# A change to a kernel

A Trainium2 kernel in Tile. Each change is traced through the code before it is run; then its result is given, and at the end why.

## The kernel

This version passes the check below. Parts that the changes do not touch are left out, as marked.

~~~python
from contextlib import ExitStack
from functools import partial
import concourse.bass as bass
import concourse.tile as tile
from concourse import mybir
from concourse._compat import with_exitstack
from concourse.masks import make_identity
F32 = mybir.dt.float32
BF16 = mybir.dt.bfloat16
I32 = mybir.dt.int32
AF = mybir.ActivationFunctionType
OP = mybir.AluOpType
AX = mybir.AxisListType
ET = mybir.EngineType
PSUM = bass.MemoryType.PSUM
DRAM = bass.MemoryType.DRAM
P = 128
BIG = 1.0e30
# ... lines 19 to 23 left out
BINS, TOP = 48, 44
CH = 13
@with_exitstack
def gnn_moe_kernel(ctx: ExitStack, tc: tile.TileContext, a: dict, out: bass.AP):
    nc = tc.nc
    x, src, dst = a["x"], a["src"], a["dst"]
    N, D = x.shape
    NE = src.shape[0]
    H, C = a["L0_gnn_attn_l"].shape
    NT = (N + P - 1) // P
    NFULL = N // P
    NTAIL = N - NFULL * P
    NR = (NE + P - 1) // P
    NCK = 7
    SB = EB // 3
    assert D == H * C == 2 * P and NCK * P >= NR + 2 * EB and NT <= P
    keep = ctx.enter_context(tc.tile_pool(name="keep", bufs=1))
    whole = tc.tile_pool(name="whole", bufs=1)
    feats = whole.__enter__()
    dram = ctx.enter_context(tc.tile_pool(name="dram", bufs=1, space=DRAM))
    x_all = feats.tile([P, NT, D], F32, name="x_all")
# ... lines 45 to 50 left out
    ident = keep.tile([P, P], F32, name="ident")
# ... lines 52 to 68 left out
    up_d = dram.tile([NCK * P, P], F32, name="up_d")
# ... lines 70 to 75 left out
    fast = keep.tile([P, 1], F32, name="fast")
    n_gen = keep.tile([1, 1], I32, name="n_gen")
    heads = keep.tile([P, NCK], F32, name="heads")
    pos = keep.tile([P, 1], F32, name="posn")
    nc.gpsimd.iota(pos, pattern=[[0, 1]], base=0, channel_multiplier=1,
                   allow_small_or_imprecise_dtypes=True)
    ones = keep.tile([P, P], F32, name="ones")
# ... lines 83 to 89 stand in the diff
        hi_i = ep.tile([P, NCK], I32, name="hi_i")
        nc.vector.tensor_copy(hi_i, first)
        nc.vector.tensor_single_scalar(hi_i, hi_i, 7, op=OP.arith_shift_right)
        hi = ep.tile([P, NCK], F32, name="hi")
        nc.vector.tensor_copy(hi, hi_i)
        lo = ep.tile([P, NCK], F32, name="lo")
        nc.vector.scalar_tensor_tensor(lo, hi, -float(P), first, op0=OP.mult, op1=OP.add)
        ph = small()
# ... lines 98 to 109 left out
        nc.vector.tensor_tensor_scan(run[:, 1:], hist, zero, 0.0, OP.add, OP.add)
        pc = small()
        nc.tensor.matmul(pc[:, :NT], before, hist, start=True, stop=False)
        nc.tensor.matmul(pc[:, :NT], ones, run[:, :NT], start=False, stop=True)
        at = ep.tile([P, 2, NT + 1], F32, name="at")
        nc.vector.memset(at[:, 0, NT:], float(NE // P))
        nc.vector.memset(at[:, 1, NT:], float(NE % P))
# ... lines 117 to 129 stand in the diff
        below = ep.tile([P, 1], F32, name="below")
        nc.vector.tensor_scalar_add(below, pos, -1.0)
        nc.vector.tensor_scalar(shift, iota_f, below, None, op0=OP.is_equal)
        wrap = ep.tile([P, P], F32, name="wrap")
        nc.vector.tensor_scalar(wrap, iota_f, float(P - 1), None, op0=OP.is_equal)
        is0 = ep.tile([P, 1], F32, name="is0")
        nc.vector.tensor_single_scalar(is0, pos, 0.0, op=OP.is_equal)
# ... lines 137 to 158 left out
        cum = ep.tile([P, NT + 1, BINS], BF16, name="cum_k")
# ... lines 160 to 172 left out
        rank = ep.tile([P, NT], F32, name="rank_n")
        for g in range(0, NT, 7):
# ... lines 175 to 179 left out
            pl = ep.tile(sv, F32, name="place", bufs=2)
            nc.vector.tensor_add(pl, pw, tot[:, 1:2, :].to_broadcast(sv))
            nc.vector.tensor_mul(pl, pl, hot[:, g : g + 7, :])
            nc.vector.tensor_reduce(rank[:, g : g + 7], pl, AX.X, OP.add)
        rank_i = ep.tile([P, NT], I32, name="rank_i")
        nc.vector.tensor_copy(rank_i, rank)
        def put(t):
            i = nc.gpsimd.indirect_dma_start(
                out=meta_d[:, :], out_offset=bass.IndirectOffsetOnAxis(ap=rank_i[:, t : t + 1], axis=0),
                in_=meta[:, t, :], in_offset=None,
# ... lines 190 to 196 stand in the diff
        nc.vector.tensor_copy(node_s, ms[:, :, 0])
        nc.vector.tensor_copy(node_i, ms[:, :, 0])
# ... lines 199 to 208 left out
    def room(ep, ps, bad):
# ... lines 210 to 219 left out
        nc.vector.tensor_reduce(bad[:, 1:2], caps, AX.X, OP.max)
        pb = ps.tile([P, 512], F32, name="order_ps", bufs=1)
        nc.tensor.matmul(pb[:, :2], ones, bad, start=True, stop=True)
        nc.vector.tensor_reduce(fast, pb[:, :2], AX.X, OP.add)
        nc.vector.tensor_single_scalar(fast, fast, 0.0, op=OP.is_equal)
# ... lines 225 to 231 stand in the diff
            nc.gpsimd.memset(r, pad)
            full, part = NE // P, NE % P
            last = full // P
            nc.scalar.dma_start(
                r[:, 0:last, :], v[0 : last * P * P].rearrange("(c p e) -> p c e", p=P, e=P)
            )
            rest = full - last * P
# ... lines 239 to 241 left out
            if part:
                nc.scalar.dma_start(
                    r[rest : rest + 1, last, :part],
                    v[full * P : NE].rearrange("(p e) -> p e", p=1),
# ... lines 246 to 248 left out
            f = ep.tile([P, NCK, P], F32, name=f"rows_f_{name}")
            nc.vector.tensor_copy(f, r)
# ... lines 251 to 262 stand in the diff
        nc.gpsimd.iota(up, pattern=[[P, NCK]], base=1, channel_multiplier=1,
                       allow_small_or_imprecise_dtypes=True)
# ... lines 265 to 274 stand in the diff
        for c in range(NCK):
            hit = ep.tile([P, NT], F32, name="hit", bufs=2)
            nc.vector.tensor_scalar(hit, w_lo, dmax[:, c : c + 1], None, op0=OP.is_le)
            nc.vector.scalar_tensor_tensor(hit, w_hi, dmin[:, c : c + 1], hit, op0=OP.is_ge, op1=OP.mult)
# ... lines 279 to 285 stand in the diff
        ext = ep.tile([NT, 2], F32, name="ext")
        nc.vector.tensor_reduce(ext, red, AX.X, OP.max)
        nc.vector.tensor_scalar(ext[:, 1:2], ext[:, 1:2], -1.0, float(NCK * P), op0=OP.mult, op1=OP.add)
        nc.vector.tensor_tensor(ext[:, 1:2], ext[:, 1:2], ext[:, 0:1], OP.min)
        pr = eps_p.tile([1, 2, NT], F32, name="pr", bufs=1)
        for i in range(2):
            nc.tensor.transpose(pr[:, i, :], ext[:, i : i + 1], ident[:NT, :NT])
# ... lines 293 to 301 stand in the diff
        va = ep.tile([125, NW], I32, name="va")
        nc.scalar.dma_start(va, dst.rearrange("(p e) -> p e", e=NW))
        vb = ep.tile([125, NW], I32, name="vb")
        nc.gpsimd.memset(vb, N)
        nc.scalar.dma_start(vb[:124, :], dst[1 : 1 + 124 * NW].rearrange("(p e) -> p e", e=NW))
        nc.scalar.dma_start(vb[124:125, : NW - 1], dst[1 + 124 * NW : NE].rearrange("(p e) -> p e", p=1))
# ... lines 308 to 322 stand in the diff
        nc.vector.tensor_scalar(xn, x_all[:, t, :], mean, rstd, op0=OP.subtract, op1=OP.mult)
        pT = psum.tile([P, 2, P], F32, name="ln_pT")
        for k in range(2):
            nc.tensor.transpose(pT[:, k, :], xn[:, k * P : (k + 1) * P], ident)
        nc.scalar.copy(xT, pT)
# ... lines 328 to 343 left out
    def project(psum, xT, we):
        ph = psum.tile([P, D + 2 * H], F32, name="proj")
# ... lines 346 to 351 left out
    def gnn0():
        W0 = D + H
        t0_d = dram.tile([NT * P, W0], F32, name="t0_d")
        a0_d = dram.tile([NT * P, H], F32, name="a0_d")
        with tc.tile_pool(name="g0", bufs=2) as pool, tc.tile_pool(name="g0w", bufs=1) as wp, \
                tc.tile_pool(name="g0p", bufs=2, space=PSUM) as psum:
            we = gat_weight(wp, a["L0_gnn_weight"], (a["L0_gnn_attn_r"], a["L0_gnn_attn_l"]))
            for g, n in groups:
                mv, rs = ln_stats(pool, x_all[:, g : g + n, :], n)
                hb = pool.tile([P, n, D + 2 * H], F32, name="hb")
                for i in range(n):
                    xT = pool.tile([P, 2, P], F32, name="xT", bufs=3)
                    ln_transposed(pool, psum, g + i, mv[:, i, 0:1], rs[:, i : i + 1], xT)
                    ph = project(psum, xT, we)
                    nc.scalar.copy(hb[:, i, :], ph)
                r = slice(g * P, (g + n) * P)
                nc.sync.dma_start(t0_d[r, :].rearrange("(t p) d -> p t d", p=P), hb[:, :, :W0])
                nc.sync.dma_start(a0_d[r, :].rearrange("(t p) d -> p t d", p=P), hb[:, :, W0:])
        return t0_d, a0_d
# ... lines 371 to 376 left out
        steps = []
# ... lines 378 to 381 left out
    def heads0(pool, q):
        n = q["n"]
        q["s"] = s = pool.tile([P, n, H], F32, name="s")
        nc.vector.tensor_add(s, q["al"], q["gt"][:, :, D:])
        nc.vector.scalar_tensor_tensor(s, s, 0.01, s, op0=OP.mult, op1=OP.max)
        q["m"] = m = pool.tile([P, n], F32, name="m")
        nc.vector.tensor_reduce(m, s, AX.X, OP.max)
        nc.vector.tensor_sub(s, s, m[:, :, None].to_broadcast([P, n, H]))
        nc.scalar.activation(s, s, AF.Exp)
# ... lines 391 to 410 left out
    NB = 256
    NTB = NB // P
    REG = NT * P + NB
    RW = D + 8
    C_WD, C_W1, C_E0, C_TOK, C_S, C_R = D, D + 1, D + 2, D + 3, D + 4, D + 5
    class Routed:
        def __init__(self, name, n_e, b_cols, keep_pool, ids, own=False):
# ... lines 418 to 421 left out
            self.parts = dram.tile([2 * self.part, D], F32, name=f"{name}_parts")
            self.table = dram.tile([n_e * REG + NB, RW], F32, name=f"{name}_rows")
            kp = keep_pool
            rank = kp.tile([P, n_e], F32, name="rank")
            nc.gpsimd.iota(rank, pattern=[[-1, n_e]], base=n_e, channel_multiplier=0,
                           allow_small_or_imprecise_dtypes=True)
            reg = kp.tile([P, n_e], F32, name="reg")
            nc.gpsimd.iota(reg, pattern=[[REG, n_e]], base=0, channel_multiplier=0,
                           allow_small_or_imprecise_dtypes=True)
            eid = kp.tile([P, n_e], F32, name="eid")
            nc.gpsimd.iota(eid, pattern=[[1, n_e]], base=0, channel_multiplier=0,
                           allow_small_or_imprecise_dtypes=True)
            valid = kp.tile([P, 1], F32, name="valid")
# ... lines 435 to 441 stand in the diff
            self.full = kp.tile([P, n_e], F32, name="full")
            nc.vector.memset(self.full, 0.0)
            self.end = kp.tile([P, n_e], F32, name="end")
# ... lines 445 to 452 stand in the diff
                nc.vector.tensor_scalar_add(self.null[:, i, C_TOK : C_TOK + 1], pos, float(NT * P + i * P))
            nc.sync.dma_start(
                self.table[self.null_row : self.null_row + NB, :].rearrange("(t p) d -> p t d", p=P), self.null
# ... lines 456 to 466 left out
        def choose(self, pool, g, n, rw, sc, pad):
            n_e = self.n_e
            shape = [P, n, n_e]
            rank_b = self.rank[:, None, :].to_broadcast(shape)
            hots = pool.tile([P, 2, n, n_e], F32, name="hots")
            tops = pool.tile([P, 2, n], F32, name="tops")
            firsts = pool.tile([P, 2, n], F32, name="firsts")
            for i in range(2):
                nc.vector.tensor_reduce(tops[:, i, :], sc, AX.X, OP.max)
                hot = hots[:, i]
                nc.vector.tensor_tensor(hot, sc, tops[:, i, :, None].to_broadcast(shape), OP.is_equal)
                nc.vector.tensor_mul(hot, hot, rank_b)
                nc.vector.tensor_reduce(firsts[:, i, :], hot, AX.X, OP.max)
                nc.vector.tensor_tensor(hot, rank_b, firsts[:, i, :, None].to_broadcast(shape), OP.is_equal)
                if i == 0:
                    nc.vector.scalar_tensor_tensor(sc, hot, -BIG, sc, op0=OP.mult, op1=OP.add)
            w2 = pool.tile([P, n], F32, name="w2")
            nc.vector.tensor_sub(w2, tops[:, 1, :], tops[:, 0, :])
            nc.scalar.activation(w2, w2, AF.Exp)
            nc.vector.tensor_copy(rw[:, :, C_E0], firsts[:, 0, :])
            nc.vector.tensor_copy(rw[:, :, C_TOK], self.ids[:, g : g + n])
            took = pool.tile(shape, F32, name="took")
            nc.vector.tensor_add(took, hots[:, 0], hots[:, 1])
            if pad:
                nc.vector.tensor_scalar_mul(took[:, n - 1, :], took[:, n - 1, :], self.valid)
            cum = pool.tile([P, n + 1, n_e], F32, name="cum")
            nc.vector.memset(cum[:, 0, :], 0.0)
# ... lines 494 to 503 stand in the diff
            n, n_e, rw, w2, hots, pp = st["n"], self.n_e, st["rw"], st["w2"], st["hots"], st["pp"]
            shape = [P, n, n_e]
            w1 = pool.tile([P, n], F32, name="w1")
            nc.vector.tensor_scalar_add(w1, w2, 1.0)
            nc.vector.reciprocal(w1, w1)
            nc.vector.tensor_mul(w2, w2, w1)
            nc.vector.tensor_sub(rw[:, :, C_WD], w1, w2)
            nc.vector.tensor_copy(rw[:, :, C_W1], w2)
            base = pool.tile([P, n_e], F32, name="base")
            nc.vector.tensor_add(base, self.cnt, self.reg)
            at = pool.tile(shape, F32, name="at")
            nc.vector.tensor_add(at, pp.rearrange("p (t e) -> p t e", e=n_e), base[:, None, :].to_broadcast(shape))
            nc.vector.tensor_mul(hots, hots, at[:, None, :, :].to_broadcast([P, 2, n, n_e]))
            slot_f = pool.tile([P, 2, n], F32, name="slot_f")
# ... lines 518 to 523 stand in the diff
                np_ = NTAIL if pad and i == n - 1 else P
                put = nc.gpsimd.indirect_dma_start(
                    out=self.table[:, :],
                    out_offset=bass.IndirectOffsetOnAxis(ap=slot[:np_, c, i : i + 1], axis=0),
                    in_=rw[:np_, i, :], in_offset=None,
                )
                self.apart(put, "puts")
                tc.add_to_no_dep_group(f"{self.name}puts", put.ins)
            return [partial(one, i, c) for i in range(n) for c in range(2)]
        def nulls(self):
            for e in range(self.n_e):
                r = nc.values_load(self.ends_i[0:1, e : e + 1], engines=[ET.SP], min_val=0,
                                   max_val=self.n_e * REG - NB)
# ... lines 537 to 548 stand in the diff
                self.ends_i = pool.tile([1, n_e], I32, name="ends_i")
                nc.vector.tensor_copy(self.ends_i, ends)
# ... lines 551 to 586 stand in the diff
        def expert(self, li, j):
            return nc.values_load(li[0:1, 0, j : j + 1], engines=[ET.SP], min_val=0, max_val=self.n_e - 1)
        def fetch(self, pool, li, j, out_bias):
            e = self.expert(li, j)
            r = nc.values_load(li[0:1, 1, j : j + 1], engines=[ET.SP], min_val=0, max_val=self.null_row)
            xr = pool.tile([P, NTB, RW], F32, name="xr", bufs=4)
            nc.sync.dma_start(xr, self.table[bass.ds(r, NB), :].rearrange("(t p) d -> p t d", p=P))
# ... lines 594 to 598 left out
        def turned(self, pool, psum, xn):
            pT = psum.tile([P, 2, NB], F32, name="pT", bufs=1 if self.own else 2)
# ... lines 601 to 619 left out
            y = pool.tile([P, D], F32, name="by", bufs=4 if self.own else 8)
# ... lines 621 to 627 left out
        def send(self, y, tok):
            put = nc.gpsimd.indirect_dma_start(
# ... lines 630 to 634 left out
        def due(self, n_rows, last):
            return self.n_blocks if last else max(0, -(-(2 * n_rows - self.n_e * (NB - 1)) // NB))
    def ffn0(t0_d, a0_d, metas, order_pool):
        NX = a["L0_ffn_expert_w1"].shape[0]
        RH = a["L0_ffn_router_w1"].shape[1]
        with tc.tile_pool(name="f0", bufs=1) as fp, tc.tile_pool(name="f0r", bufs=2) as rp, \
                tc.tile_pool(name="f0w", bufs=4) as wp, tc.tile_pool(name="f0h", bufs=2) as hp, \
                tc.tile_pool(name="g0b", bufs=2) as gp:
            bc = fp.tile([P, NX, 4], F32, name="b12c")
            with tc.tile_pool(name="f0cp", bufs=1, space=PSUM) as psum:
# ... lines 645 to 651 left out
            rw2 = fp.tile([P, NX], F32, name="rw2")
            nc.scalar.dma_start(rw2, a["L0_ffn_router_w2"])
            rb2 = fp.tile([P, NX], F32, name="rb2")
            bcast_rows(rb2, a["L0_ffn_router_b2"])
# ... lines 656 to 675 stand in the diff
                    nc.vector.tensor_sub(sc, sc, m[:, :, None].to_broadcast([P, n, NX]))
                    nc.scalar.activation(sc, sc, AF.Exp)
                def softmax(q):
                    n, sc, m = q["n"], q["sc"], q["sm"]
# ... lines 680 to 688 stand in the diff
                        nc.scalar.activation(rw[:, i, :D], x_all[:, g + i, :], AF.Identity,
                                             bias=sh[:, i : i + 1], scale=rs[:, i : i + 1])
                def turn(q):
                    n, rw = q["n"], q["rw"]
                    pT = psum.tile([P, 2, NB], F32, name="pT", bufs=2)
# ... lines 694 to 707 left out
                def layer(b, i):
                    hi = b["xT"] if i == 0 else b["h1"]
                    ho = b[f"h{i + 1}"] = hp.tile([P, 2, NB], F32, name=f"h{i + 1}")
                    ph = psum.tile([P, 2, NB], F32, name="ph", bufs=2)
                    for m in range(2):
                        for k in range(2):
                            nc.tensor.matmul(ph[:, m, :], b["ws"][i][:, k, m * P : (m + 1) * P], hi[:, k, :],
                                             start=(k == 0), stop=(k == 1))
                    for m in range(2):
                        nc.scalar.activation(ho[:, m, :], ph[:, m, :], AF.Relu,
                                             bias=b["bcol"][:, 2 * i + m : 2 * i + m + 1])
                def outer(b):
                    py = psum.tile([P, NTB, D], F32, name="py", bufs=2)
                    for i in range(NTB):
                        for k in range(2):
                            nc.tensor.matmul(py[:, i, :], b["h2"][:, k, i * P : (i + 1) * P], b["ws"][2][:, k, :],
# ... lines 724 to 754 stand in the diff
                            nc.vector.memset(open_["rw"][:, :, C_S:], 0.0)
# ... lines 756 to 782 stand in the diff
                    if takes is None and not metas and s >= len(pairs):
                        takes = sources(order_pool)
                    extra = []
# ... lines 786 to 793 stand in the diff
                                if k == last_kind and k != 1:
                                    nc.gpsimd.memset(gap, 0.0)
# ... lines 796 to 826 stand in the diff
        bias_b = keep.tile([P, D], F32, name="bias_b")
        bcast_rows(bias_b, a["L1_gnn_bias"])
        with tc.tile_pool(name="g1w", bufs=1) as wp:
# ... lines 830 to 842 stand in the diff
        general(tab, bias_b)
        nc.vector.tensor_scalar_mul(bias_b, bias_b, fast)
        return tab, bias_b
    def halves(tab):
        return tab.rearrange("n (a d) -> (n a) d", a=2)
    def gather(pool, tab, t, between):
        K = CAPS[t]
        n_c = -(-K // CH)
        cuts = [K * c // n_c for c in range(n_c + 1)]
        own = pool.tile([P, D + 2 * H + D], F32, name="own", bufs=4)
# ... lines 853 to 869 left out
    def scores(pool, q):
        W1 = D + H
        K, own, t = q["K"], q["own"], q["t"]
# ... lines 873 to 895 left out
        al, own = q["al"], q["own"]
# ... lines 897 to 905 left out
            nc.tensor.matmul(po, ident, q["own"][:, :D], start=True, stop=False)
# ... lines 907 to 912 left out
        nc.vector.scalar_tensor_tensor(x3, y, 0.0, q["own"][:, D + 2 * H :], op0=OP.max, op1=OP.add)
    def general(tab, bias_b):
        W1 = D + H
        CX = D + 2 * H
        with tc.tile_pool(name="g1s", bufs=1) as sp, tc.tile_pool(name="g1k", bufs=1) as wk, \
# ... lines 918 to 971 left out
        cur = old[:, 1, :]
# ... lines 973 to 1022 left out
    def ffn1(tab, bias_b):
        NX, _, HD = a["L1_ffn_W1"].shape
        NM = HD // P
        with tc.tile_pool(name="f1", bufs=1) as fp, tc.tile_pool(name="f1r", bufs=2) as rp, \
                tc.tile_pool(name="f1w", bufs=2) as wp, tc.tile_pool(name="f1h", bufs=2) as hp, \
                tc.tile_pool(name="g1a", bufs=2) as ap_, \
                tc.manual_schedule(engines={ET.SP, ET.PE, ET.Activation, ET.DVE, ET.Pool}):
            with tc.tile_pool(name="f1cp", bufs=1, space=PSUM) as psum:
                b1c = bias_columns(fp, psum, a["L1_ffn_b1"], "b1")
            wg = fp.tile([P, 2, NX], F32, name="wg")
            nc.scalar.dma_start(wg, a["L1_ffn_Wg"].rearrange("(k p) h -> p k h", p=P))
            bg = fp.tile([P, NX], F32, name="bg")
# ... lines 1035 to 1044 stand in the diff
                def fetch(li, j):
                    e, xr, bcol, ob = moe.fetch(hp, li, j, a["L1_ffn_b2"])
                    w1 = wp.tile([P, 2, HD], F32, name="w1")
                    nc.sync.dma_start(
                        w1, a["L1_ffn_W1"][bass.ds(e, 1)].rearrange("e (k p) h -> p (e k) h", p=P))
                    return dict(li=li, j=j, xr=xr, bcol=bcol, ob=ob, w1=w1)
# ... lines 1051 to 1055 left out
                def inner(b):
                    b["hT"] = hT = hp.tile([P, NM, NB], F32, name="hT")
                    for m0 in range(0, NM, 2):
                        ph = psum.tile([P, 2, NB], F32, name="ph", bufs=2)
# ... lines 1060 to 1070 left out
                        py = psum.tile([P, D], F32, name="py", bufs=2)
# ... lines 1072 to 1100 left out
                while s < len(seq) or ready or new or cur or prev or q1 or q2 or group or outbox or coming:
# ... lines 1102 to 1109 left out
                    if q2 is not None:
                        grp, i = q2["grp"], q2["i"]
                        if "rw" not in grp:
                            grp["rw"] = rp.tile([P, grp["n"], RW], F32, name="rw", bufs=4)
                            grp["sc"] = rp.tile([P, grp["n"], NX], F32, name="sc", bufs=4)
# ... lines 1115 to 1125 left out
                        pT = psum.tile([P, 2, NB], F32, name="pT", bufs=1)
# ... lines 1127 to 1143 left out
                    if new is not None:
                        new["xT"] = moe.turned(hp, psum, xn_b)
                    if q2 is not None:
                        pl = gate(xT)
                    if group is not None:
                        st = moe.choose(rp, group["g"], group["n"], group["rw"], group["sc"], group["pad"])
                    if q2 is not None:
                        nc.vector.tensor_add(grp["sc"][:, i, :], pl[:, :NX], bg)
# ... lines 1152 to 1158 stand in the diff
                        messages(q1, c)
# ... lines 1160 to 1166 stand in the diff
                    q0 = None
                    if s < len(seq):
                        grp0, i0, end0 = seq[s]
                        q0 = gather(ap_, tab, grp0["g"] + i0, between)
                        q0.update(grp=grp0, i=i0, end=end0, half=s % 2)
                    while outbox:
                        nc.gpsimd.memset(gap, 0.0)
                        between()
                    ready, coming = ready + coming, []
                    outbox, sends = sends, []
                    if group is not None:
# ... lines 1178 to 1180 left out
                        coming = [(li, j) for j in range(done, max(done, group["due"]))]
                        done = max(done, group["due"])
                    group = q2["grp"] if q2 is not None and q2["end"] else None
                    q1, q2 = q0, q1
                    s += 1
        with tc.tile_pool(name="f1o", bufs=3) as op_:
            for g, n in groups:
                y = op_.tile([P, 2, n, D], F32, name="yg")
                k = min(n, NFULL - g)
                for c in range(2):
                    r = c * moe.part + g * P
                    eng = nc.sync if c == 0 else nc.scalar
                    eng.dma_start(y[:, c, :k, :], moe.parts[r : r + k * P, :].rearrange("(t p) d -> p t d", p=P))
                    if k < n:
                        eng.dma_start(y[:NTAIL, c, k, :], moe.parts[r + k * P : r + k * P + NTAIL, :])
                nc.vector.tensor_add(y[:, 0, :k, :], y[:, 0, :k, :], y[:, 1, :k, :])
                nc.sync.dma_start(out[g * P : (g + k) * P, :].rearrange("(t p) d -> p t d", p=P), y[:, 0, :k, :])
# ... lines 1198 to 1210 stand in the diff
    "x", "src", "dst", "L0_gnn_weight", "L0_gnn_attn_l", "L0_gnn_attn_r",
    "L0_ffn_router_w1", "L0_ffn_router_b1", "L0_ffn_router_w2", "L0_ffn_router_b2",
# ... lines 1213 to 1232 left out
~~~

## The check

Each version is built for the chip and then run in the instruction-level simulator with its race detector on. The run must end, and the outputs must be finite and agree with the reference within bounds. A version can fail by a data race, a semaphore race, a deadlock, NaN or inf, wrong values, a read of memory that it has not written, or a refusal by the build. The simulator fills memory that was never written with NaN and refuses most reads of bytes that still belong to an earlier tile. Tile gives a tile its slot at its first write; tiles of one tag take their slots in the order in which the code first writes them, while other ready work may be reordered; a deadlock over slots is found when the kernel is built.

## Change 1, to the kernel above

~~~diff
--- before.py
+++ after.py
@@ -83,7 +83,7 @@
     nc.vector.memset(ones, 1.0)
     before = keep.tile([P, P], F32, name="before")
     nc.vector.tensor_scalar(before, iota_f, pos, None, op0=OP.is_gt)
-    def order(ep, ps):
+    def order(ep, ps, wp):
         def small():
             return ps.tile([P, 512], F32, name="order_ps", bufs=1)
         first = heads
@@ -117,13 +117,17 @@
         nc.vector.tensor_scalar(at[:, 0, :NT], pc[:, :NT], -1.0, 0.0, op0=OP.add, op1=OP.max)
         row_i = ep.tile([P, NT], I32, name="row_i")
         nc.vector.tensor_copy(row_i, at[:, 0, :NT])
+        wins = []
         for g in range(0, NT, 7):
-            wv = ep.tile([P, 7, P], F32, name="win", bufs=2)
+            wv = wp.tile([P, 7, P], F32, name=f"win{g}")
+            wins.append((g, wv))
             for t in range(7):
                 nc.gpsimd.indirect_dma_start(
                     out=wv[:, t, :], out_offset=None, in_=up_d[:, :],
                     in_offset=bass.IndirectOffsetOnAxis(ap=row_i[:, g + t : g + t + 1], axis=0),
                 )
+        yield None
+        for g, wv in wins:
             nc.vector.tensor_tensor(wv, wv, w_row[:, g : g + 7, None].to_broadcast([P, 7, P]), OP.is_lt)
             nc.vector.tensor_reduce(at[:, 1, g : g + 7], wv, AX.X, OP.add)
         shift = ep.tile([P, P], F32, name="shift")
@@ -190,7 +194,7 @@
             )
             tc.declare_no_dep(i.ins, group="metaputs", reason="each row is written once")
             tc.add_to_no_dep_group("metaputs", i.ins)
-        return [partial(put, t) for t in range(NT)]
+        yield [partial(put, t) for t in range(NT)]
     def sources(ep):
         ms = ep.tile([P, NT, 4], F32, name="meta_s")
         nc.sync.dma_start(ms, meta_d.rearrange("(t p) m -> p t m", p=P))
@@ -225,7 +229,8 @@
         ng = ep.tile([1, 1], F32, name="ng")
         nc.vector.tensor_scalar(ng, fast[0:1, :], -float(NT), float(NT), op0=OP.mult, op1=OP.add)
         nc.vector.tensor_copy(n_gen, ng)
-    with tc.tile_pool(name="edges", bufs=1) as ep, tc.tile_pool(name="edges_ps", bufs=2, space=PSUM) as eps_p:
+    bad = keep.tile([P, 2], F32, name="bad")
+    def edges(ep, eps_p):
         rows = {}
         for name, v, pad in (("src", src, 0), ("dst", dst, -1)):
             r = ep.tile([P, NCK, P], I32, name=f"rows_{name}")
@@ -251,12 +256,19 @@
             rows[name] = f
         nc.scalar.dma_start(dst_d.rearrange("(c p) e -> p c e", p=P), rows["dst"])
         for c in range(NCK):
-            pt = eps_p.tile([P, 2, P], F32, name="pt")
+            pt = eps_p.tile([P, 2, P], F32, name="pt", bufs=1)
             nc.tensor.transpose(pt[:, 0, :], rows["src"][:, c, :], ident)
             nc.tensor.transpose(pt[:, 1, :], rows["dst"][:, c, :], ident)
             nc.vector.tensor_copy(src_i[:, c * P : (c + 1) * P], pt[:, 0, :])
             nc.scalar.copy(dst_f[:, c * P : (c + 1) * P], pt[:, 1, :])
         nc.vector.tensor_copy(dst_i, dst_f[:, :NT])
+        lifted = ep.tile([P, NCK, P], F32, name="lifted")
+        nc.vector.tensor_scalar(lifted, rows["dst"], 0.0, BIG, op0=OP.is_lt, op1=OP.mult)
+        nc.vector.tensor_add(lifted, lifted, rows["dst"])
+        nc.scalar.dma_start(up_d.rearrange("(c p) e -> p c e", p=P), lifted)
+        nc.vector.tensor_copy(heads, rows["dst"][:, :, 0])
+        return rows["dst"], lifted
+    def spans(ep, eps_p, dst_rows, lifted):
         w_hi = ep.tile([P, NT], F32, name="w_hi")
         nc.vector.tensor_scalar_add(w_hi, w_lo, float(P - 1))
         up = ep.tile([P, NCK], F32, name="up")
@@ -265,10 +277,7 @@
         down = ep.tile([P, NCK], F32, name="down")
         nc.vector.tensor_scalar(down, up, -1.0, float(NCK * P + 1), op0=OP.mult, op1=OP.add)
         dmax = ep.tile([P, NCK], F32, name="dmax")
-        nc.vector.tensor_reduce(dmax, rows["dst"], AX.X, OP.max)
-        lifted = ep.tile([P, NCK, P], F32, name="lifted")
-        nc.vector.tensor_scalar(lifted, rows["dst"], 0.0, BIG, op0=OP.is_lt, op1=OP.mult)
-        nc.vector.tensor_add(lifted, lifted, rows["dst"])
+        nc.vector.tensor_reduce(dmax, dst_rows, AX.X, OP.max)
         dmin = ep.tile([P, NCK], F32, name="dmin")
         nc.vector.tensor_reduce(dmin, lifted, AX.X, OP.min)
         red = ep.tile([NT, 2, NCK], F32, name="red")
@@ -279,7 +288,7 @@
             keys = ep.tile([P, 2, NT], F32, name="keys", bufs=2)
             nc.vector.tensor_scalar_mul(keys[:, 0, :], hit, up[:, c : c + 1])
             nc.vector.tensor_scalar_mul(keys[:, 1, :], hit, down[:, c : c + 1])
-            pk = eps_p.tile([NT, 2, P], F32, name="pk")
+            pk = eps_p.tile([NT, 2, P], F32, name="pk", bufs=1)
             for i in range(2):
                 nc.tensor.transpose(pk[:, i, :], keys[:, i, :], ident)
             nc.vector.tensor_reduce(red[:, :, c], pk, AX.X, OP.max)
@@ -293,9 +302,6 @@
         rng_f = ep.tile([1, 2, NT], F32, name="rng_f")
         nc.vector.tensor_copy(rng_f, pr)
         nc.vector.tensor_copy(rng, rng_f)
-        nc.scalar.dma_start(up_d.rearrange("(c p) e -> p c e", p=P), lifted)
-        nc.vector.tensor_copy(heads, rows["dst"][:, :, 0])
-        bad = keep.tile([P, 2], F32, name="bad")
         nc.vector.memset(bad, 0.0)
         NW = NE // 125
         assert NW * 125 == NE
@@ -308,15 +314,19 @@
         falls = ep.tile([125, NW], F32, name="falls")
         nc.vector.tensor_tensor(falls, va, vb, OP.is_gt)
         nc.vector.tensor_reduce(bad[:125, 0:1], falls, AX.X, OP.max)
-    def ln_stats(pool, xs, n):
+    def ln_moments(pool, xs, n):
         st = pool.tile([P, n, 6], F32, name="ln_st")
         mv = pool.tile([P, n, 2], F32, name="ln_mv")
         for i in range(n):
             nc.vector.bn_stats(st[:, i, :], xs[:, i, :])
             nc.vector.bn_aggr(mv[:, i, :], st[:, i, :])
-        rs = pool.tile([P, n], F32, name="ln_rs")
+        return mv, pool.tile([P, n], F32, name="ln_rs")
+    def ln_finish(mv, rs):
         nc.scalar.activation(rs, mv[:, :, 1], AF.Sqrt, bias=eps)
         nc.vector.reciprocal(rs, rs)
+    def ln_stats(pool, xs, n):
+        mv, rs = ln_moments(pool, xs, n)
+        ln_finish(mv, rs)
         return mv, rs
     def ln_transposed(pool, psum, t, mean, rstd, xT):
         xn = pool.tile([P, D], F32, name="xn")
@@ -435,7 +445,7 @@
             nc.vector.tensor_scalar(valid, pos, float(NTAIL), None, op0=OP.is_lt)
             posb = kp.tile([P, 1], F32, name="posb")
             nc.vector.tensor_scalar_mul(posb, pos, float(NB))
-            self.rank, self.reg, self.eid, self.pos, self.posb = rank, reg, eid, pos, posb
+            self.rank, self.reg, self.eid, self.pos = rank, reg, eid, pos
             self.ones, self.before, self.valid = ones, before, valid
             self.cnt = kp.tile([P, n_e], F32, name="cnt")
             nc.vector.memset(self.cnt, 0.0)
@@ -445,8 +455,11 @@
             nc.vector.memset(self.end, 0.0)
             self.zero = kp.tile([P, n_e], F32, name="zero")
             nc.vector.memset(self.zero, 0.0)
-            self.blk = kp.tile([P, 3], F32, name="blk")
-            nc.vector.memset(self.blk, 0.0)
+            self.blk = kp.tile([P, 2], F32, name="blk")
+            nc.vector.memset(self.blk[:, 0:1], 0.0)
+            nc.vector.memset(self.blk[:, 1:2], float(self.null_row))
+            self.reg_b = kp.tile([P, n_e], F32, name="reg_b")
+            nc.vector.tensor_scalar(self.reg_b, reg, posb, float(self.null_row), op0=OP.add, op1=OP.subtract)
             self.null = kp.tile([P, NTB, RW], F32, name="null")
             nc.vector.memset(self.null, 0.0)
             for i in range(NTB):
@@ -494,10 +507,11 @@
             for i in range(n):
                 nc.vector.tensor_add(cum[:, i + 1, :], cum[:, i, :], took[:, i, :])
             return dict(n=n, rw=rw, w2=w2, hots=hots, took=took, cum=cum)
-        def count(self, pool, psum, st):
+        def count(self, small, st):
             n, n_e = st["n"], self.n_e
-            pm = psum.tile([P, 512], F32, name="rt_small", bufs=1)
-            st["pp"] = pp = pm[:, : n * n_e]
+            st["pp"] = pp = small[:, 288 : 288 + n * n_e]
+            st["pt"] = pt = small[:, 352 : 352 + n_e]
+            nc.tensor.matmul(pt, self.ones, st["cum"][:, n, :], start=True, stop=True)
             nc.tensor.matmul(pp, self.before, st["took"].rearrange("p t e -> p (t e)"), start=True, stop=False)
             nc.tensor.matmul(pp, self.ones, st["cum"][:, :n, :].rearrange("p t e -> p (t e)"), start=False, stop=True)
         def place(self, pool, st):
@@ -518,6 +532,7 @@
             nc.vector.tensor_reduce(slot_f, hots, AX.X, OP.add)
             slot = pool.tile([P, 2, n], I32, name="slot", bufs=3)
             nc.vector.tensor_copy(slot, slot_f)
+            nc.vector.tensor_add(self.cnt, self.cnt, st["pt"])
             return slot
         def scatters(self, n, rw, slot, pad):
             def one(i, c):
@@ -537,12 +552,8 @@
                 nc.sync.dma_start(
                     self.table[bass.ds(r, NB), :].rearrange("(t p) d -> p t d", p=P), self.null
                 )
-        def listed(self, pool, psum, last, cum):
+        def listed(self, pool, last):
             n_e = self.n_e
-            pm = psum.tile([P, 512], F32, name="rt_small", bufs=1)
-            pt = pm[:, 256 : 256 + n_e]
-            nc.tensor.matmul(pt, self.ones, cum, start=True, stop=True)
-            nc.vector.tensor_add(self.cnt, self.cnt, pt)
             if last:
                 ends = pool.tile([1, n_e], F32, name="ends")
                 nc.vector.tensor_add(ends, self.cnt[0:1, :], self.reg[0:1, :])
@@ -551,36 +562,31 @@
             ci = pool.tile([P, n_e], I32, name="ci")
             nc.vector.tensor_scalar_add(ci, self.cnt, float(NB - 1 if last else 0))
             nc.vector.tensor_single_scalar(ci, ci, NB.bit_length() - 1, op=OP.arith_shift_right)
-            full = pool.tile([P, n_e], F32, name="full_n")
+            full = pool.tile([P, n_e], F32, name="full_n", bufs=3)
             nc.vector.tensor_copy(full, ci)
             more = pool.tile([P, n_e], F32, name="more")
             nc.vector.tensor_sub(more, full, self.full)
-            end = pool.tile([P, n_e], F32, name="end_n")
+            end = pool.tile([P, n_e], F32, name="end_n", bufs=3)
             nc.vector.tensor_tensor_scan(end, more, self.zero, self.end[:, n_e - 1 : n_e], OP.add, OP.add)
             start = pool.tile([P, n_e], F32, name="start")
             nc.vector.tensor_sub(start, end, more)
-            sel = pool.tile([P, 3, n_e], F32, name="sel")
-            m = sel[:, 2, :]
+            m = pool.tile([P, n_e], F32, name="hits")
+            sel = pool.tile([P, 2, n_e], F32, name="sel")
             nc.vector.tensor_scalar(sel[:, 0, :], start, self.pos, None, op0=OP.is_gt)
             nc.vector.scalar_tensor_tensor(m, end, self.pos, sel[:, 0, :], op0=OP.is_gt, op1=OP.subtract)
             nc.vector.tensor_sub(start, self.full, start)
-            nc.vector.scalar_tensor_tensor(start, start, float(NB), self.reg, op0=OP.mult, op1=OP.add)
+            nc.vector.scalar_tensor_tensor(start, start, float(NB), self.reg_b, op0=OP.mult, op1=OP.add)
             nc.vector.tensor_mul(sel[:, 1, :], start, m)
             nc.vector.tensor_mul(sel[:, 0, :], self.eid, m)
-            got = pool.tile([P, 3], F32, name="got")
+            got = pool.tile([P, 2], F32, name="got")
             nc.vector.tensor_reduce(got, sel, AX.X, OP.add)
             nc.vector.tensor_add(self.blk, self.blk, got)
-            nc.vector.tensor_copy(self.full, full)
-            nc.vector.tensor_copy(self.end, end)
-            lst = pool.tile([P, 2], F32, name="lst")
-            nc.vector.tensor_copy(lst[:, 0:1], self.blk[:, 0:1])
-            nc.vector.tensor_scalar(lst[:, 1:2], self.posb, float(self.null_row), None, op0=OP.subtract)
-            nc.vector.tensor_mul(lst[:, 1:2], lst[:, 1:2], self.blk[:, 2:3])
-            nc.vector.scalar_tensor_tensor(lst[:, 1:2], lst[:, 1:2], float(self.null_row), self.blk[:, 1:2],
-                                           op0=OP.add, op1=OP.add)
-            pl = pm[0:1, 256:512].rearrange("p (a b) -> p a b", a=2)
+            self.full, self.end = full, end
+        def written(self, pool, psum):
+            pm = psum.tile([P, 2, NB], F32, name="pT", bufs=1 if self.own else 2)
+            pl = pm[0:1, :, :P]
             for i in range(2):
-                nc.tensor.transpose(pl[:, i, :], lst[:, i : i + 1], ident)
+                nc.tensor.transpose(pl[:, i, :], self.blk[:, i : i + 1], ident)
             li = pool.tile([1, 2, P], I32, name="li", bufs=6)
             nc.vector.tensor_copy(li, pl)
             return li
@@ -656,20 +662,21 @@
             moe = Routed("f0", NX, bc.rearrange("p e m -> p (e m)"), fp, w_row)
             with tc.tile_pool(name="f0p", bufs=2, space=PSUM) as psum, \
                     tc.manual_schedule(engines={ET.SP, ET.PE, ET.Activation, ET.DVE, ET.Pool}):
+                small = psum.tile([P, 512], F32, name="rt_small", bufs=1)
                 def hidden(q):
                     n = q["n"] * P
-                    ph = psum.tile([P, 512], F32, name="rt_small", bufs=1)
+                    ph = small[:, : 2 * P]
                     for k in range(2):
                         nc.tensor.matmul(ph[:, :n], rw1[:, k, :], q["xT"][:, k, :n], start=(k == 0), stop=(k == 1))
                     q["rh"] = rh = rp.tile([P, 2 * P], F32, name="rh")
                     nc.scalar.activation(rh[:, :n], ph[:, :n], AF.Relu, bias=rb1)
                 def logits(q):
                     n, sc = q["n"], q["sc"]
-                    pl = psum.tile([P, 512], F32, name="rt_small", bufs=1)
+                    pl = small[:, 256 : 256 + n * NX]
                     for i in range(n):
                         nc.tensor.matmul(pl[:, i * NX : (i + 1) * NX], q["rh"][:, i * P : (i + 1) * P], rw2,
                                          start=True, stop=True)
-                    nc.vector.tensor_add(sc, pl[:, : n * NX].rearrange("p (t e) -> p t e", e=NX),
+                    nc.vector.tensor_add(sc, pl.rearrange("p (t e) -> p t e", e=NX),
                                          rb2[:, None, :].to_broadcast([P, n, NX]))
                     q["sm"] = m = rp.tile([P, n], F32, name="sm")
                     nc.vector.tensor_reduce(m, sc, AX.X, OP.max)
@@ -680,9 +687,9 @@
                     nc.vector.tensor_reduce(m, sc, AX.X, OP.add)
                     nc.vector.reciprocal(m, m)
                     nc.vector.tensor_mul(sc, sc, m[:, :, None].to_broadcast([P, n, NX]))
-                def normal(q):
+                def normal(q, mv, rs):
                     g, n, rw = q["g"], q["n"], q["rw"]
-                    mv, rs = ln_stats(rp, x_all[:, g : g + n, :], n)
+                    ln_finish(mv, rs)
                     sh = rp.tile([P, n], F32, name="shift")
                     nc.vector.scalar_tensor_tensor(sh, mv[:, :, 0], -1.0, rs, op0=OP.mult, op1=OP.mult)
                     for i in range(n):
@@ -724,31 +731,29 @@
                                              start=(k == 0), stop=(k == 1))
                     return [partial(moe.send, *moe.put(hp, b, i, py[:, i, :])) for i in range(NTB)]
                 pairs = [(t, min(2, NT - t)) for t in range(0, NT, 2)]
+                sizes = [4, 8, 8, 8, 8, 8, 4, 1]
+                assert sum(sizes) == NT
                 gap = fp.tile([1, 1], F32, name="gap")
                 metas, takes = list(metas), None
                 ready, coming, new = [], [], []
                 results, dispatch = [], []
                 done = rows_in = 0
-                q1 = q2 = group = open_ = None
+                q1 = q2 = open_ = g1 = g2 = g3 = None
                 s, last_kind = 0, None
-                while s < len(pairs) or ready or coming or new or q1 or q2 or group or results or dispatch or metas \
-                        or takes is None or takes:
+                while s < len(pairs) or ready or coming or new or q1 or q2 or g1 or g2 or g3 or results or dispatch \
+                        or metas or takes is None or takes:
                     cur, new = new, [fetch(*b) for b in ready[:2]]
                     ready = ready[2:]
+                    if q1 is not None:
+                        heads0(gp, q1)
+                    if q2 is not None:
+                        logits(q2)
                     for b in cur:
                         layer(b, 0)
                     if q1 is not None:
-                        heads0(gp, q1)
-                    if q2 is not None:
-                        hidden(q2)
-                    if group is not None:
-                        st = moe.choose(rp, group["g"], group["n"], group["rw"], group["sc"], group["last"])
-                    for b in cur:
-                        layer(b, 1)
-                    if q1 is not None:
                         mixed0(gp, q1)
                         if open_ is None:
-                            n = min(4, NT - q1["g"])
+                            n = sizes.pop(0)
                             open_ = dict(g=q1["g"], n=n, last=q1["g"] + n == NT)
                             open_["rw"] = rp.tile([P, n, RW], F32, name="rw", bufs=3)
                             open_["sc"] = rp.tile([P, n, NX], F32, name="sc", bufs=3)
@@ -756,27 +761,35 @@
                         o = q1["g"] - open_["g"]
                         q1["rw"] = open_["rw"][:, o : o + q1["n"], :]
                         q1["sc"] = open_["sc"][:, o : o + q1["n"], :]
-                        normal(q1)
                         q1["closes"] = None
                         if o + q1["n"] == open_["n"]:
                             q1["closes"], open_ = open_, None
+                        mv, rs = ln_moments(rp, x_all[:, q1["g"] : q1["g"] + q1["n"], :], q1["n"])
                     if q2 is not None:
-                        logits(q2)
+                        softmax(q2)
+                    for b in cur:
+                        layer(b, 1)
+                    if q1 is not None:
+                        normal(q1, mv, rs)
                     sent = []
                     for b in cur:
                         sent += outer(b)
-                    if group is not None:
-                        moe.count(rp, psum, st)
-                    if q2 is not None:
-                        softmax(q2)
+                    if g2 is not None:
+                        moe.count(small, g2["st"])
+                    if g3 is not None:
+                        g3["li"] = moe.written(rp, psum)
                     if q1 is not None:
                         turn(q1)
                     for b in new:
                         b["w"], b["tok"], b["first"] = moe.places(hp, b["xr"], b["bcol"], b["j"])
                         b["xT"] = moe.turned(hp, psum, b["xr"])
-                    if group is not None:
-                        slot = moe.place(rp, st)
-                        li = moe.listed(rp, psum, group["last"], st["cum"][:, group["n"], :])
+                    if q1 is not None:
+                        hidden(q1)
+                    if g1 is not None:
+                        g1["st"] = moe.choose(rp, g1["g"], g1["n"], g1["rw"], g1["sc"], g1["last"])
+                    if g2 is not None:
+                        g2["slot"] = moe.place(rp, g2["st"])
+                        moe.listed(rp, g2["last"])
                     q0, steps = None, []
                     if s < len(pairs):
                         q0, steps = takes0(gp, t0_d, a0_d, *pairs[s])
@@ -786,8 +799,9 @@
                     if s >= 2 and metas:
                         extra, metas = metas[:3], metas[3:]
                     elif takes:
-                        extra, takes = takes[:9], takes[9:]
-                    lists = [results, steps, dispatch, extra]
+                        extra, takes = takes[:5], takes[5:]
+                    lists = [results, steps, dispatch[:8], extra]
+                    dispatch = dispatch[8:]
                     while any(lists):
                         for k, x in enumerate(lists):
                             if x:
@@ -796,31 +810,22 @@
                                 x.pop(0)()
                                 last_kind = k
                     results = sent
-                    ready, coming = ready + coming, []
-                    dispatch = []
-                    if group is not None:
-                        dispatch = moe.scatters(group["n"], group["rw"], slot, group["last"])
-                        if group["last"]:
+                    if g2 is not None:
+                        dispatch += moe.scatters(g2["n"], g2["rw"], g2["slot"], g2["last"])
+                        if g2["last"]:
                             moe.nulls()
-                        rows_in += min(group["n"] * P, N - group["g"] * P)
-                        due = max(done, moe.due(rows_in, group["last"]))
-                        coming, done = [(li, j) for j in range(done, due)], due
-                    group = q2["closes"] if q2 is not None else None
+                    if not dispatch:
+                        ready, coming = ready + coming, []
+                    if g3 is not None:
+                        rows_in += min(g3["n"] * P, N - g3["g"] * P)
+                        due = max(done, moe.due(rows_in, g3["last"]))
+                        coming += [(g3["li"], j) for j in range(done, due)]
+                        done = due
+                    g1, g2, g3 = q2["closes"] if q2 is not None else None, g1, g2
                     q1, q2 = q0, q1
                     s += 1
-            for g, n in [(g, min(5, NT - g)) for g in range(0, NT, 5)]:
-                for c in range(2):
-                    y = rp.tile([P, n, D], F32, name="yg", bufs=3)
-                    r = c * moe.part + g * P
-                    k = min(n, NFULL - g)
-                    nc.sync.dma_start(y[:, :k, :], moe.parts[r : r + k * P, :].rearrange("(t p) d -> p t d", p=P))
-                    xs = x_all[:, g : g + k, :]
-                    nc.vector.tensor_add(xs, xs, y[:, :k, :])
-                    if k < n:
-                        nc.sync.dma_start(y[:NTAIL, k, :], moe.parts[r + k * P : r + k * P + NTAIL, :])
-                        xs = x_all[:NTAIL, NFULL, :]
-                        nc.vector.tensor_add(xs, xs, y[:NTAIL, k, :])
-    def gnn1():
+        return moe
+    def gnn1(moe0):
         W1 = D + H
         CX = D + 2 * H
         tab = dram.tile([NT * P, CX + D], F32, name="t1_d")
@@ -830,13 +835,25 @@
             with tc.tile_pool(name="g1", bufs=2) as pool, tc.tile_pool(name="g1p", bufs=2, space=PSUM) as psum:
                 we = gat_weight(wp, a["L1_gnn_W"], (a["L1_gnn_att_src"], a["L1_gnn_att_dst"]))
                 for g, n in groups:
+                    for c in range(2):
+                        y = pool.tile([P, n, D], F32, name="yg", bufs=4)
+                        r = c * moe0.part + g * P
+                        k = min(n, NFULL - g)
+                        eng = nc.sync if c == 0 else nc.scalar
+                        eng.dma_start(y[:, :k, :], moe0.parts[r : r + k * P, :].rearrange("(t p) d -> p t d", p=P))
+                        xs = x_all[:, g : g + k, :]
+                        nc.vector.tensor_add(xs, xs, y[:, :k, :])
+                        if k < n:
+                            eng.dma_start(y[:NTAIL, k, :], moe0.parts[r + k * P : r + k * P + NTAIL, :])
+                            xs = x_all[:NTAIL, NFULL, :]
+                            nc.vector.tensor_add(xs, xs, y[:NTAIL, k, :])
                     mv, rs = ln_stats(pool, x_all[:, g : g + n, :], n)
                     hb = pool.tile([P, n, CX], F32, name="hb")
                     for i in range(n):
                         xT = pool.tile([P, 2, P], F32, name="xT", bufs=3)
                         ln_transposed(pool, psum, g + i, mv[:, i, 0:1], rs[:, i : i + 1], xT)
                         ph = project(psum, xT, we)
-                        nc.vector.tensor_copy(hb[:, i, :], ph)
+                        nc.scalar.copy(hb[:, i, :], ph)
                     tv = tab[g * P : (g + n) * P, :].rearrange("(t p) d -> p t d", p=P)
                     nc.sync.dma_start(tv[:, :, :CX], hb)
                     nc.sync.dma_start(tv[:, :, CX:], x_all[:, g : g + n, :])
@@ -1035,10 +1052,11 @@
             bcast_rows(bg, a["L1_ffn_bg"])
             moe = Routed("f1", NX, b1c, fp, node_s, own=True)
             with tc.tile_pool(name="f1p", bufs=2, space=PSUM) as psum:
+                small = psum.tile([P, 512], F32, name="rt_small", bufs=1)
                 weights = psum.tile([P, 2, 256], F32, name="weights", bufs=1)
                 sums = psum.tile([P, 2, D], F32, name="sums", bufs=1)
                 def gate(xT):
-                    pl = psum.tile([P, 512], F32, name="rt_small", bufs=1)
+                    pl = small[:, 256 : 256 + NX]
                     for k in range(2):
                         nc.tensor.matmul(pl[:, :NX], xT[:, k, :], wg[:, k, :], start=(k == 0), stop=(k == 1))
                     return pl
@@ -1152,7 +1170,7 @@
                     if n_c:
                         total(sums, q1, 0)
                     if group is not None:
-                        moe.count(rp, psum, st)
+                        moe.count(small, st)
                     if new is not None:
                         new["w"], new["tok"], new["first"] = moe.places(hp, new["xr"], new["bcol"], new["j"])
                     for c in range(1, n_c):
@@ -1160,7 +1178,8 @@
                         total(sums, q1, c)
                     if group is not None:
                         slot = moe.place(rp, st)
-                        li = moe.listed(rp, psum, group["last"], st["cum"][:, group["n"], :])
+                        moe.listed(rp, group["last"])
+                        li = moe.written(rp, psum)
                     def between():
                         if outbox:
                             outbox.pop(0)()
@@ -1198,13 +1217,19 @@
                 if k < n:
                     nc.vector.tensor_add(y[:NTAIL, 0, k, :], y[:NTAIL, 0, k, :], y[:NTAIL, 1, k, :])
                     nc.sync.dma_start(out[NFULL * P : N, :], y[:NTAIL, 0, k, :])
-    t0_d, a0_d = gnn0()
     with tc.tile_pool(name="order", bufs=1) as order_pool, \
             tc.tile_pool(name="order_ps", bufs=1, space=PSUM) as order_psum:
-        metas = order(order_pool, order_psum)
-        ffn0(t0_d, a0_d, metas, order_pool)
+        with tc.tile_pool(name="edges", bufs=1) as ep, tc.tile_pool(name="edges_ps", bufs=1, space=PSUM) as eps_p, \
+                tc.tile_pool(name="windows", bufs=1) as windows:
+            dst_rows, lifted = edges(ep, eps_p)
+            ordered = order(order_pool, order_psum, windows)
+            next(ordered)
+            t0_d, a0_d = gnn0()
+            metas = next(ordered)
+            spans(ep, eps_p, dst_rows, lifted)
+        moe0 = ffn0(t0_d, a0_d, metas, order_pool)
         room(order_pool, order_psum, bad)
-    tab, bias_b = gnn1()
+    tab, bias_b = gnn1(moe0)
     whole.__exit__(None, None, None)
     ffn1(tab, bias_b)
 _INS = [
~~~

### Trace

1. Hunks in order.
 - `order` takes `wp`. The window tile goes from tag `win`, `bufs=2`, to seven tags `win{g}`. `yield None` splits the gathers from their use, and the final `return` becomes a `yield`.
 - The allocation of `bad` from `keep` moves up, ahead of `edges`. The edge block becomes `edges` (rows, `src_i`, `dst_f`, `dst_i`, `lifted`, `up_d`, `heads`) and `spans` (`rng`, `bad`). `pt` and `pk` get `bufs=1`.
 - `ln_stats` splits into `ln_moments` and `ln_finish`.
 - `Routed`: `blk` has two columns, `reg_b` is new, `posb` is no longer an attribute, and `full_n`/`end_n` get three slots and are kept by reference.
 - `count` writes columns 288.. and 352.. of one tile `small`. `place` adds `pt` to `cnt`. `listed` loses PSUM, and `written` uses tag `pT`.
 - `ffn0`: one `small`, groups `sizes`, stages g1/g2/g3, dispatch of 8 per trip, ready gated on dispatch.
 - The sum of `parts` into `x_all` moves to `gnn1`. `ffn1` gets `small`. The tail has a new call order.

2. Generator and sources. The tail calls `edges`, then `next(ordered)`, `gnn0`, `next(ordered)`, `spans`. The first half of `order` reads `heads` and gathers from `up_d`. Both are written in `edges`: `nc.scalar.dma_start(up_d..., lifted)` and `tensor_copy(heads, ...)`. `pc` is read into `at` before the yield, so a later `small()` on the single `order_ps` slot is not held. `win0`..`win42` each receive seven full gathers and are read only after the yield, while `windows` is still open. The returned closures use `meta` and `rank_i` from `order_pool`, which outlives `ffn0`. `bad` is memset in `spans` before `room`. Every name has its writer first.

3. PSUM in the edge phase. `order_ps` has 1 bank, `pt`, `pk` and `pr` 3, and `gnn0`'s `proj` and `ln_pT` with `bufs=2` take 4: exactly 8. `gat_weight(wp, ...)` receives no PSUM pool, and its body is left out. `f0p`: `rt_small` 1, `pT` 2, `ph` 2, `py` 2, plus `order_ps`: 8. `f1p`: `rt_small`, `weights`, `sums`, `pT` 1 each, `ph` 2, `py` 2: 8. The printed tags fit.

4. SBUF in the edge phase. Windows hold 7 × 3584 = 25088 B, five edge tiles of 3584 B make 17920 B, and `x_all` is 49·1024 = 50176 B. The order pool and parts of `keep` are left out, so no total can be formed; these parts are far below the 208 KiB the Trainium skill gives as usable. In `ffn0`, `rw` grows from 4 to 8 tiles: 3 × 4 × 264 × 4 = 12672 B. Its `yg`, 3 × 5 × 1024 = 15360 B, goes away, and so do the two `win` slots, so that phase does not visibly grow.

5. Columns of `small`. `hidden` uses 0..255, since n ≤ 2 tiles. `logits` uses 256 to 256 + 2·NX. With NX = 8, which fits the 64-column room, that ends at 272; `pp` with n = 8 fills 288..351 and `pt` 352..359. NX itself is an input shape not printed; the layout is consistent with 8. `ffn1`'s group length is also left out; a length of 7 or 8 fits.

6. Does a `start=True` on one region spoil another? The Trainium skill's PSUM page says `first_mm` clears bits across bank and quadrants, not data. In `count`, `pt` is a complete group first. Then `pp` opens with `before` and the `ones` matmul follows immediately on PE, whose order is fixed by `manual_schedule`. No start falls between them. `hidden` comes after `count` and before `place`, but it only clears bits; the data of `pp` and `pt` stay. The next accumulating group starts with its own `start=True`. Closed.

7. Can engines collide in this bank? ACT reads `ph` while DVE reads `pp` in `place`. `small` is one tile, and Tile serialises different engines on one bank within a tensor. All such waits point backwards in program order, so no cycle arises.

8. Stages by hand. There are 25 pairs and NT = 49. Pair 0 is q1 at s=1. Closing trips: A(4) 2, B 6, C 10, D 14, E 18, F 22, G(4) 24, H(1) 25. All sizes before the last are even, and pair 24 has one tile, so no pair crosses a boundary. From close c: q2 at c+1, choose c+2, count and place c+3, scatters from c+4, `written` c+4.

9. `rw` with three slots: D opens at 11, and A's 8 scatters go at 6. G opens at 23, and D's go at 18 and 19. H opens at 25, and E's go at 22 and 23. Every release is issued before the reuse. `hots`, `took`, `cum` and `w2` have two slots: at s=27 `choose(H)` runs while G awaits `place`. That is two live sets, and F's was finished at 25. `slot` with three slots: F made at 25 and scattered by 27, G at 27, H at 28. Fits.

10. Can a block be fetched before its rows are scattered? B: place at 9 adds 16; s=10 issues 8, the check sees 8 left, and then B's blocks enter `coming`; s=11 issues the rest and `if not dispatch` moves them. At the end: F's last 8 go at 27, but G's 8 are appended, so F waits. At 28 G's go and H's 2 are appended. At 29 those go, and F and G become ready; H's list enters `coming` and moves at 30. Puts therefore precede fetch in program order. The body of `apart` is left out, but its call is unchanged. `nulls()` at 28 writes beyond `cnt + reg`, clear of H's rows.

11. Is the block map still the same? Before: (posb − null_row)·Σm + null_row + Σm·(NB·(full−start)+reg). Now: null_row + Σm·(NB·(full−start)+reg+posb−null_row), with `blk[:, 1:2]` set to null_row. These are equal, and every value is an integer below 2^24. `null_row` must be set in lines left out before `self.table`; the printed lines after it only use it.

12. `written` for G runs at 28 on PE before `listed` for H changes `blk` on DVE later in that trip, and the write waits on the read. `full_n`/`end_n`: one old and one new tile live, three slots. `li` has six slots for eight lists: G reuses A's, which has no readers as `due(512)` is 0. H reuses B's, whose blocks are taken two per trip from s=12. Those loads are long past by 29.

13. `cnt`: `place` forms `base` from `cnt` before adding `pt` as its last operation; `listed` follows. Old order of values kept. In `ffn1`, `place`, `listed`, `written` run in sequence, and `pT` with `bufs=1` is read by `li` before the next trip.

14. `hidden(q1)` follows `turn(q1)`, which makes `xT`. `logits(q2)` reads `rh` one trip later, before the next `hidden`. `rs` is first written in `ln_finish` in the same trip, before `reciprocal` reads it. Closed.

15. Loop exit: the condition includes g1, g2, g3, `dispatch` and `coming`; each drains, and `sizes` is popped exactly eight times.

16. `gnn1` loads `moe0.parts`, a tile of the open `dram` pool, and adds into `x_all` before `ln_stats`. For the tail, only `NTAIL` rows are loaded and added. No printed line between `ffn0` and `gnn1` needs the summed `x_all`. `scalar.copy` from PSUM is legal.

17. Weighing: no printed line yields a fault. The riskiest new access is the table fetch behind the split scatters, closed by `if not dispatch: ready, coming = ready + coming, []`. What remains is the exact eight-bank fit and the unseen SBUF total. The forecast is a pass.

Verdict before the run: it passes the check (chance of passing: 80 in 100).

### Result

The version passed the check.

## Why change 1 passed

A near version deadlocked:

~~~text
DeadlockException: Deadlock detected!
Tile rw_5852 (needed by I-5854, InstMemset from kernel.py::760) is waiting for a slot of tag 'rw' (without tag= or offset=, a tile's tag is its name) of pool 'f0r' (bufs=3); all of that tag's slots are held by rw_3736, rw_4788, rw_5302.
If the tiles on a line above must be live at the same time, raise bufs= for their tag or give some of them another tag.
  line 1254, in kernel: with tile.TileContext(nc) as tc:
~~~

From that version to this one:

~~~diff
--- before.py
+++ after.py
@@ -732,5 +732,5 @@
                     return [partial(moe.send, *moe.put(hp, b, i, py[:, i, :])) for i in range(NTB)]
                 pairs = [(t, min(2, NT - t)) for t in range(0, NT, 2)]
-                sizes = [8, 8, 8, 8, 8, 4, 4, 1]
+                sizes = [4, 8, 8, 8, 8, 8, 4, 1]
                 assert sum(sizes) == NT
                 gap = fp.tile([1, 1], F32, name="gap")
~~~

The place most easily broken is `rw`: three slots for eight groups. A group's tile is held from its opening until its last scatter, and scatters now come at most eight a trip from the fourth trip after the group closes (`dispatch[:8]`).

With `sizes = [4, 8, 8, 8, 8, 8, 4, 1]` the last group opens at s=25 and needs the fifth group's slot. That group closes at 18, is placed at 21, and its 16 scatters are issued at 22 and 23. The slot is free two trips early. The seventh opens at 23, after the fourth's scatters at 18 and 19.

With `[8, 8, 8, 8, 8, 4, 4, 1]` the fifth group closes at 20, is placed at 23, and scatters at 24 and 25. The eighth also opens at 25, and `nc.vector.memset(open_["rw"][:, :, C_S:], 0.0)` stands before that trip's scatters. The message names an `InstMemset` on `rw_5852` with three holders, likely the fifth, sixth and seventh groups; it does not print the chain that kept the last scatters back.

The rule drawn from the message and the code's order: in straight code, a tile's first write is safe when all accesses of the tile whose slot it takes come before it in the code; an access that comes after it closes a deadlock if it also waits on work behind that write. Only `sizes` differs.

The trace in hindsight. The forecast was right. Step 9 decided it, on step 8's closing trips: "H opens at 25, and E's go at 22 and 23". That is exactly the margin the near version loses. Step 17 named the table fetch, not `rw`, as riskiest; the near run shows `rw` is the tight one. Step 5 rested on NX = 8 and on an unprinted group length in `ffn1`; step 12's `due` figure rests on NX = 8 too. Steps 3, 4 and 10 left out the bodies of `gat_weight`, the order pool and `apart`. The pass settles for this build that slots, banks and space fit; it settles nothing about the chip.

To carry over. When scatters are spread over later trips and group sizes are uneven, tabulate for each group its opening trip and its last scatter's trip, and check that group k's last scatter is issued before group k+bufs opens, above all where small groups end the list.
